# A change to a kernel

A Trainium2 kernel in raw Bass. Each change is traced through the code before it is run; then its result is given, and at the end why.

## The inputs

From the reference program:

~~~python
kernel_name = 'mk_gps_d1_gnn_r8_06b73c'
~~~

The reference program's inputs, by name, type and shape:

~~~text
x: float32 [12500, 256]
src: int32 [200000]
dst: int32 [200000]
L0_gnn_W: float32 [256, 256]
L0_gnn_att_src: float32 [4, 64]
L0_gnn_att_dst: float32 [4, 64]
L0_gnn_bias: float32 [256]
L0_mix_w_qkv: float32 [256, 768]
L0_mix_b_qkv: float32 [768]
L0_mix_kln_g: float32 [32]
L0_mix_kln_b: float32 [32]
L0_mix_vln_g: float32 [32]
L0_mix_vln_b: float32 [32]
L0_mix_w1: float32 [256, 256]
L0_mix_b1: float32 [256]
L0_mix_w2: float32 [256, 256]
L0_mix_b2: float32 [256]
L0_ffn_attention_mask: float32 [8, 1, 1, 512]
L0_ffn_wr: float32 [256, 1]
L0_ffn_br: float32 [1]
L0_ffn_w1: float32 [256, 1024]
L0_ffn_b1: float32 [1024]
L0_ffn_w2: float32 [1024, 256]
L0_ffn_b2: float32 [256]
~~~

## The kernel

This version passes the check below. Parts that the changes do not touch are left out, as marked.

~~~python
import numpy as np
import concourse.bass as bass
from concourse import mybir
from contextlib import ExitStack
FP32 = mybir.dt.float32
BF16 = mybir.dt.bfloat16
I32 = mybir.dt.int32
ALU = mybir.AluOpType
ACT = mybir.ActivationFunctionType
AX = mybir.AxisListType.X
P = 128
CT = 32
IT = 2
ACT_G = 2
W = 40
BIG = 1e38
PEN = 2.0 ** 125
FAR = 1e30
def ds(start, size):
    return bass.ds(start, size)
class Chain:
    def __init__(self, eng, sem, base=0):
        self.eng, self.sem, self.base, self.n = eng, sem, base, 0
    def __call__(self, ins):
        ins.then_inc(self.sem, 1)
        self.n += 1
        self.eng.wait_ge(self.sem, self.base + self.n)
def gps_kernel(nc, n_nodes, n_edges, x, src, dst, Wg, att_src, att_dst, g_bias, w_qkv, b_qkv, kln_g, kln_b,
               vln_g, vln_b, m_w1, m_b1, m_w2, m_b2, f_wr, f_br, f_w1, f_b1, f_w2, f_b2, out):
    D, HG, HM = 256, 4, 8
    CG, CM = D // HG, D // HM
    FH = 4 * D
    FC = FH // P
    NPAD = x.shape[0]
    NB = NPAD // P
    NP = NB // 2
    EP = src.shape[0]
    NT = EP // P
    ROW = D + 2 * HG
    TR = D + HG
    K_SEL = max(1, int(0.5 * n_nodes)) - 1
    NQ = -(-K_SEL // (2 * P))
    EPS = 1e-5
    TAIL = n_nodes - (NB - 1) * P
    IC = CT // IT
    KB = W + 2
    MAXT = n_edges // P + 1 + W + 2 * NB
    NPRX = -(-MAXT // (2 * CT))
    NIX = (2 * NPRX + 1) * IC
    NSX = (2 * NPRX + 2) * CT + W
    FIXED = (NP - 1) // 2
    RW = W + 2 * HG + 2
    GB = 7
    NGB = NB // GB
    SJ = 16
    HT = 4
    SORT_AT = 28
    DUMMY = float(NPAD)
# ... lines 59 to 61 left out
    with ctx:
        def sb(name, shape, dt=FP32):
            return ctx.enter_context(nc.sbuf_tensor(name, shape, dt))
        def sem(name):
            return ctx.enter_context(nc.semaphore(name))
        tab_d = nc.dram_tensor("tab_d", [NPAD + 1, TR], FP32).ap()
        xnT_d = nc.dram_tensor("xnT_d", [NP, P, 2 * 2 * P], FP32).ap()
        pair_d = nc.dram_tensor("pair_d", [EP + P, 2], I32).ap()
        rows_d = nc.dram_tensor("rows_d", [NPAD, RW], FP32).ap()
        accP_d = nc.dram_tensor("accP_d", [(NB + 2) * P, ROW], FP32).ap()
        z_d = nc.dram_tensor("z_d", [NPAD, D], FP32).ap()
        base_d = nc.dram_tensor("base_d", [NPAD, D], FP32).ap()
        perm_d = nc.dram_tensor("perm_d", [NPAD, 2], FP32).ap()
        bank = [ctx.enter_context(nc.psum_tensor(f"bank{i}", [P, 512], FP32)) for i in range(8)]
        accf = sb("acc", [P, (NB + 2) * ROW])[:, :]
        acc = accf.rearrange("p (b r) -> p b r", r=ROW)
        iota_f = sb("iota_f", [P, P])
        pcol = sb("pcol", [P, 1])
        ident = sb("ident", [P, P])
        ones = sb("ones", [P, P])
        stat = sb("stat", [P, NB, 2])
        wnode = sb("wnode", [P, NB])
        kvw = sb("kvw", [P, 2, 2 * D])
        bkv = sb("bkv", [P, 2 * D])
        valid_last = sb("valid_last", [P, 1])
        block_base = sb("block_base", [P, NB])
        pos_i = sb("pos_i", [P, NB], I32)
        nodeP = sb("nodeP", [P, NB + 1, 2 * HG + 2])
        sidxF = sb("sidxF", [P, NSX])
        penI = sb("penI", [P, NIX], BF16)
        itab = sb("itab", [1, NIX + NB + 4 * NPRX + 8], I32)
        FB0, ST0, MI0 = NIX, NIX + NB, NIX + NB + 4 * NPRX
        G = sb("G", [P, 2, CT, ROW])
        sidx = sb("sidx", [P, 2, CT], I32)
        rs = sb("rs", [P, 2, 16])
        zb = sb("zb", [P, P], BF16)
        shared = sb("shared", [P, 4 * D + 2 * D])
        kv = shared[:, 0:4 * D].rearrange("p (a n) -> p a n", a=2)
        xtk = shared[:, 4 * D:6 * D].rearrange("p (k n) -> p k n", k=2)
        sq = bank[0][:, :]
        NV = 2 * HG
        nv = sb("nv", [P, 2, IC, NV])
        WORK = 800
        work = sb("work", [P, WORK])
        o = [0]
        def piece(n, p=P):
            a = work[0:p, o[0]:o[0] + n]
            o[0] += n
            return a
        U1, U2, U4, U3 = CT * HG, IC * HG, HG, IC * HG
        U = piece(U1 + U2 + U4 + U3)
        We = piece(U1 + U2 + U4)
        GW = HG * (IC + 1)
        penF = piece(GW + 1)
        L0, fw, bw = piece(GW), piece(GW), piece(GW)
        mI = piece(IC * HG)
        sng = piece(1)
        assert o[0] <= WORK
        o[0] = 0
        hm, hs = piece(HG), piece(HG)
        hU = piece(HT * HG + 2 * HG)
        hW = piece(HT * HG + HG)
        hoff = piece(1)
        hval, hidxF = piece(HT), piece(HT)
        hsum = piece(ROW)
        tix, hidx = piece(1).bitcast(I32), piece(HT).bitcast(I32)
        hwin = piece(2 * HT).bitcast(I32)
        assert o[0] <= WORK
        Gf = G[:, :, :, :].rearrange("p a t r -> p (a t r)")
        stg = Gf[:, CT * ROW:CT * ROW + NB * W].rearrange("p (b w) -> p b w", w=W)
        go = [0]
        def gpiece(n):
            a = Gf[:, go[0]:go[0] + n]
            go[0] += n
            return a
# ... lines 137 to 145 left out
        row_out, dummy_ready, dummy_out = sem("row_out"), sem("dummy_ready"), sem("dummy_out")
        x_in = [sem("x_in0"), sem("x_in1")]
        vnm = sem("vnm")
        x_var, x_std, xn_ready, xn_T, xt_ready, xp_ready, row_ready = (
            sem("x_var"), sem("x_std"), sem("xn_ready"), sem("xn_T"), sem("xt_ready"), sem("xp_ready"), sem("row_ready"))
        vln = sem("vln")
        tab_out = [sem("tab_out0"), sem("tab_out1")]
        xt_out = [sem("xt_out0"), sem("xt_out1")]
        stg_in = [sem(f"stg_in{g}") for g in range(NB // 14)]
        node_in, flat_done, flat_step = sem("node_in"), sem("flat_done"), sem("flat_step")
        sidx_ready, nv_ready = sem("sidx_ready"), sem("nv_ready")
        rows_in = [sem("rows_in0"), sem("rows_in1")]
        u_ready, w_ready, g_ready, a_scaled = sem("u_ready"), sem("w_ready"), sem("g_ready"), sem("a_scaled")
        vfac = sem("vfac")
        xtk_in, oe_used, sum_added = sem("xtk_in"), sem("oe_used"), sem("sum_added")
        vck, vkv = sem("vck"), sem("vkv")
        kv_mm, kv_biased, kv_sq, kv_var, kv_std, kv_norm, kv_acc = (
            sem("kv_mm"), sem("kv_biased"), sem("kv_sq"), sem("kv_var"), sem("kv_std"), sem("kv_norm"), sem("kv_acc"))
        acc_out, acc_ready, own_in = sem("acc_out"), sem("acc_ready"), [sem("own_in0"), sem("own_in1")]
        vhv, vho, tix_ready, hwin_in, hidx_ready, hrow_in, hu_ready, hw_ready, heavy_done = (
            sem("vhv"), sem("vho"), sem("tix_ready"), sem("hwin_in"), sem("hidx_ready"), sem("hrow_in"), sem("hu_ready"),
            sem("hw_ready"), sem("heavy_done"))
        pace = sem("pace")
        mw_in, mw_pe, mw_dve = sem("mw_in"), sem("mw_pe"), sem("mw_dve")
        n_in = [sem("n_in0"), sem("n_in1")]
        h_mm, h_act, o_mm, e_out, rec_ready, u_scaled, t_ready, sc_ready, x_scaled, x_read = (
# ... lines 172 to 187 left out
        def settled(eng, semaphore, value):
            eng.wait_ge(semaphore, value)
            eng.sem_inc(pace, 1)
        def barrier(eng, n):
            eng.drain().then_inc(bar, 1)
            eng.wait_ge(bar, 5 * n)
# ... lines 194 to 204 left out
        pr_s, pr_d = gpiece(NT).bitcast(I32), gpiece(NT).bitcast(I32)
        assert go[0] <= 2 * CT * ROW
        ao = [0]
        def apiece(n):
            a = accf[:, ao[0]:ao[0] + n]
            ao[0] += n
            return a
# ... lines 212 to 261 left out
        def first_steps(eng, step):
            step(0, 0, 0)
            with eng.Fori(0, R2 - 1) as r:
                step(2 * r + 1, 1, r)
                step(2 * r + 2, 0, r + 1)
            step(NP - 2, 1, R2 - 1, True, False)
            step(NP - 1, 0, R2, False, False)
        def chunks(eng, tail_bound, body):
            with eng.Fori(0, FIXED) as r:
                body(2 * r, 0, r, True)
                body(2 * r + 1, 1, r, True)
            with eng.Fori(FIXED, tail_bound) as r:
                body(2 * r, 0, r, False)
                body(2 * r + 1, 1, r, False)
        go[0] = 0
        wq = gpiece(2 * D).rearrange("p (c n) -> p c n", c=2)
        wqT = gpiece(2 * D).rearrange("p (c n) -> p c n", c=2)
        kvd = gpiece(2 * P).rearrange("p (c n) -> p c n", c=2)
        m1T = gpiece(2 * D).rearrange("p (c n) -> p c n", c=2)
# ... lines 281 to 288 left out
        vrow = gpiece(2 * CM).rearrange("p (k n) -> p k n", k=2)
        svk = gpiece(4)
        mt1 = gpiece(P)
        mt2 = gpiece(P)
# ... lines 293 to 297 left out
        def two_slots():
            return gpiece(2 * 2 * D).rearrange("p (s t n) -> p s t n", s=2, t=2)
# ... lines 300 to 308 left out
        rec, wrc = (gpiece(4 * HG).rearrange("p (s t h) -> p s t h", s=2, t=2) for _ in range(2))
        assert go[0] <= 2 * CT * ROW
        def load_mix(sp):
            wv = w_qkv.rearrange("(c p) (h n) -> p c h n", p=P, h=HM)
# ... lines 313 to 324 left out
            for k, a in ((0, vln_g), (1, vln_b)):
                sp.dma_start(vrow[:, k, :], a[None, :].to_broadcast([P, CM])).then_inc(mw_in, 16)
            sp.dma_start(gbr, g_bias[None, :].to_broadcast([P, D])).then_inc(mw_in, 16)
            sp.dma_start(b2r, m_b2[None, :].to_broadcast([P, D])).then_inc(mw_in, 16)
            sp.dma_start(wrr, f_wr.rearrange("d o -> o d").to_broadcast([P, D])).then_inc(mw_in, 16)
            sp.dma_start(brc, f_br[None, :].to_broadcast([P, 1])).then_inc(mw_in, 16)
        MW = 16 * (4 + 2 * (1 + P // CM) + 2 * (P // CM) + 2 + 4)
        def mix_weights_dve(dve, lk):
            v = nc.vector
            dve.wait_ge(mw_in, MW)
            lk(v.tensor_scalar(b2r, b2r, -1.0, None, ALU.add))
            lk(v.memset(kvd, 0.0))
            v.sem_inc(mw_dve, 1)
            gain = vrow[:, None, 0, :].to_broadcast([P, P // CM, CM])
            bias = vrow[:, None, 1, :].to_broadcast([P, P // CM, CM])
            def hv(a):
                return a.rearrange("p (h n) -> p h n", n=CM)
            for c in (0, 1):
                lk(v.tensor_scalar(mt1, bank[5][:, c * P:c * P + P], kcol[:, 0:1], None, ALU.mult))
                lk(v.tensor_tensor(hv(mt1), hv(mt1), gain, ALU.mult))
                lk(v.tensor_scalar(mt2, bank[6][:, c * P:c * P + P], kcol[:, 1:2], None, ALU.mult))
                lk(v.tensor_tensor(hv(mt2), hv(mt2), gain, ALU.mult))
                lk(v.tensor_tensor(mt1, mt1, mt2, ALU.add))
                lk(v.tensor_scalar(svk[:, 0:1], bank[5][:, 256 + c:257 + c], kcol[:, 0:1], None, ALU.mult))
                lk(v.scalar_tensor_tensor(svk[:, 0:1], kcol[:, 1:2], float(n_nodes), svk[:, 0:1], ALU.mult, ALU.add))
                lk(v.tensor_scalar(hv(mt2), bias, svk[:, 0:1], None, ALU.mult))
                lk(v.tensor_tensor(mt1, mt1, mt2, ALU.add))
                for h in range(P // CM):
                    r = slice(h * CM, (h + 1) * CM)
                    lk(v.tensor_scalar(kvd[r, c, r], mt1[r, r], 1.0 / n_nodes, None, ALU.mult))
            v.sem_inc(mw_dve, 1)
            dve.wait_ge(mw_pe, 1)
            for c in (0, 1):
                lk(v.tensor_copy(wqT[:, c, :], bank[c][:, 0:D]))
            v.sem_inc(mw_dve, 1)
            dve.wait_ge(mw_pe, 2)
            for c in (0, 1):
                lk(v.tensor_copy(m1T[:, c, :], bank[3 + c][:, 0:D]))
                lk(v.tensor_tensor(m1T[:, c, c * P:c * P + P], m1T[:, c, c * P:c * P + P], ident[:, :], ALU.add))
                lk(v.tensor_copy(kqb[:, c:c + 1], bank[2][:, c:c + 1]))
            v.sem_inc(mw_dve, 1)
            dve.wait_ge(mw_pe, 3)
            for c in (0, 1):
                lk(v.tensor_copy(wm[:, c, :], bank[c][:, 0:D]))
                lk(v.tensor_tensor(bm[:, c:c + 1], bank[2][:, 4 + c:5 + c], b1m[:, c:c + 1], ALU.add))
        def mix_weights_pe(pe):
            te = nc.tensor
            pe.wait_ge(mw_dve, 1)
            for c in (0, 1):
                for k in (0, 1):
                    last = te.transpose(bank[c][:, k * P:k * P + P], wq[:, k, c * P:c * P + P], ident[:, :])
            last.then_inc(mw_pe, 1)
            pe.wait_ge(mw_dve, 3)
            for c in (0, 1):
                te.matmul(bank[3 + c][:, 0:D], kvd[:, c, :], wqT[:, c, :], start=True, stop=True)
                last = te.matmul(bank[2][:, c:c + 1], kvd[:, c, :], bq[:, c:c + 1], start=True, stop=True)
            last.then_inc(mw_pe, 1)
            pe.wait_ge(mw_dve, 4)
            for c in (0, 1):
                for k in (0, 1):
                    te.matmul(bank[c][:, 0:D], m1T[:, k, c * P:c * P + P], w1m[:, k, :], start=(k == 0), stop=(k == 1))
            for c in (0, 1):
                for k in (0, 1):
                    last = te.matmul(bank[2][:, 4 + c:5 + c], w1m[:, k, c * P:c * P + P], kqb[:, k:k + 1], start=(k == 0), stop=(k == 1))
            last.then_inc(mw_pe, 1)
        def node_loads(sp):
            def load(q, s):
                sp.dma_start(xl[:, s, :, :], x_v[ds(q, 1)].rearrange("a p t n -> p (a t) n")).then_inc(n_in[s], 16)
                sp.dma_start(xpl[:, s, :, :], tab_v[ds(q, 1)].rearrange("a p t n -> p (a t) n")[:, :, 0:D]).then_inc(n_in[s], 16)
                sp.dma_start(xtl[:, s, :, :], xnT_d[ds(q, 1)].rearrange("a p (k n) -> p (a k) n", k=2)).then_inc(n_in[s], 16)
            def store(q, s):
                settled(sp, b_ready, q + 3)
                for view, rows in ((z_v, zz), (base_v, bb), (out_v, bb)):
                    sp.dma_start(view[ds(q, 1)].rearrange("a p t n -> p (a t) n"), rows[:, s, :, :]).then_inc(b_out[s], 16)
            def step(q, s):
                settled(sp, h_mm, q + 1)
                settled(sp, t_ready, q + 1)
                settled(sp, x_scaled, q + 1)
                load(q + 2, s)
                store(q, s)
# ... lines 405 to 414 left out
        def node_steps(eng, step):
            with eng.Fori(0, R2 - 1) as r:
                step(2 * r, 0, r, True)
                step(2 * r + 1, 1, r, True)
            step(NP - 3, 0, R2 - 1, True)
            step(NP - 2, 1, R2 - 1, True, False)
            step(NP - 1, 0, R2, False, False)
        def heads(a):
            return a.rearrange("p t (h n) -> p t h n", h=HG)
        def wide(a):
            return a[:, :, :, None].to_broadcast([P, 2, HG, CG])
        def node_dve(dve):
            v = nc.vector
            KNA, KNB = 7, 9
# ... lines 429 to 441 left out
            def attention_of(q, s, r, ck):
                dve.wait_ge(n_in[s], 48 * r + 48)
                ck(v.tensor_tensor(heads(t1[:, s]), heads(xpl[:, s]), wide(wrc[:, s]), ALU.mult))
                dve.wait_ge(u_scaled, q + 1)
                ck(v.tensor_tensor(t1[:, s], t1[:, s], uu[:, s], ALU.add))
                v.sem_inc(t_ready, 1)
                assert ck.n == KNA, ck.n
# ... lines 449 to 486 left out
        def node_pool(pool):
# ... lines 488 to 490 left out
            def own_sums(q):
                for b in (2 * q, 2 * q + 1):
                    g.indirect_dma_start(out=acc[:, b, :], out_offset=None, in_=accP_d[0:NPAD],
                                         in_offset=bass.IndirectOffsetOnAxis(ap=pos_i[:, b:b + 1], axis=0)).then_inc(own_in[q % 2], 16)
            def scale_sums(q, s):
                pool.wait_ge(rec_ready, q + 1)
                pool.wait_ge(own_in[s], 32 * (q // 2) + 32)
                g.tensor_tensor(heads(uu[:, s]), heads(acc[:, ds(2 * q, 2), 0:D]), wide(rec[:, s]), ALU.mult).then_inc(vpl, 1)
                pool.wait_ge(vpl, q + 1)
                g.tensor_tensor(uu[:, s], uu[:, s], gbr[:, None, :].to_broadcast([P, 2, D]), ALU.add).then_inc(u_scaled, 1)
            def add_b2(q, s):
                pool.wait_ge(x_scaled, q + 1)
                g.tensor_tensor(t3[:, s], t3[:, s], b2r[:, None, :].to_broadcast([P, 2, D]), ALU.add).then_inc(x_ready, 1)
            def step(q, s, r, more, more2=True):
                if q + AHEAD < NP:
                    own_sums(q + AHEAD)
                if more:
                    scale_sums(q + 1, 1 - s)
                    add_b2(q + 1, 1 - s)
                pool.wait_ge(z_ready, q + 1)
                pool.wait_ge(b_out[s], 48 * r + 48)
                g.tensor_tensor(bb[:, s], x2[:, s], zz[:, s], ALU.add).then_inc(b_ready, 1)
            AHEAD = 2
# ... lines 514 to 519 left out
        def node_act(act):
# ... lines 521 to 523 left out
            def scale_x(q, s, r):
                act.wait_ge(n_in[s], 48 * r + 48)
                act.wait_ge(sc_ready, q + 1)
                act.wait_ge(x_read, q + 1)
                for t in (0, 1):
                    last = a.activation(t3[:, s, t, :], xl[:, s, t, :], ACT.Identity, bias=sc1[:, s, t, 0:1], scale=sc1[:, s, t, 1:2])
                last.then_inc(x_scaled, 1)
            def hidden(q):
                act.wait_ge(h_mm, q + 1)
                for k in (0, 1):
                    last = a.activation(hT[:, k, :], bank[0][:, k * D:k * D + D], ACT.Gelu, bias=bm[:, k:k + 1])
                last.then_inc(h_act, 1)
            def step(q, s, r, more, more2=True):
                if more:
                    hidden(q + 1)
                act.wait_ge(v_var, q + 1)
                a.activation(var2[:, 2:4], var2[:, 0:2], ACT.Sqrt).then_inc(v_std, 1)
                if more:
                    scale_x(q + 1, 1 - s, r + s)
                    exponent(q + 1, 1 - s)
            def exponent(q, s):
                act.wait_ge(t_ready, q + 1)
                a.activation(t2[:, s], t1[:, s], ACT.Exp).then_inc(e_out, 1)
            scale_x(0, 0, 0)
            hidden(0)
# ... lines 549 to 553 left out
            def up(q, s, r):
                pe.wait_ge(n_in[s], 48 * r + 48)
                for f in (0, 1):
                    for k in (0, 1):
                        last = te.matmul(bank[0][:, f * D:f * D + D], wm[:, k, f * P:f * P + P], xtl[:, s, k, :], start=(k == 0), stop=(k == 1))
                last.then_inc(h_mm, 1)
            def down(q, s):
                pe.wait_ge(x_read, q + 1)
                pe.wait_ge(h_act, q + 1)
                for t in (0, 1):
                    for k in (0, 1):
                        last = te.matmul(bank[3 + s][:, t * D:t * D + D], hT[:, k, t * P:t * P + P], w2m[:, k, :], start=(k == 0), stop=(k == 1))
                last.then_inc(o_mm, 1)
            def step(q, s, r, more, more2=True):
                if more:
                    down(q + 1, 1 - s)
                    if more2:
                        up(q + 2, s, r + 1)
# ... lines 572 to 589 left out
        def threshold_dve(dve, lk):
# ... lines 591 to 611 left out
            KTH = 9
# ... lines 613 to 666 left out
        def threshold_pe(pe):
            te = nc.tensor
            pe.wait_ge(cnt_ready, 1)
            te.matmul(bank[3][:, 0:1], ones[:, :], wcnt[:, 0:1], start=True, stop=True).then_inc(cnt_sum, 1)
            with pe.Fori(0, 15) as j:
                pe.wait_ge(cnt_ready, j + 2)
                te.matmul(bank[3][:, 0:3], ones[:, :], cnt3, start=True, stop=True).then_inc(cnt_sum, 1)
            pe.wait_ge(cnt_ready, 17)
            te.matmul(bank[3][:, 0:1], ones[:, :], wcnt[:, 0:1], start=True, stop=True).then_inc(cnt_sum, 1)
            pe.wait_ge(cnt_ready, 18)
            te.matmul(bank[4][:, 0:NB], ones[:, :], eqm, start=True, stop=True)
            te.matmul(bank[5][:, 0:NB], lower, eqm, start=True, stop=True)
            te.matmul(bank[3][:, 0:1], ones[:, :], wcnt[:, 0:1], start=True, stop=True).then_inc(cnt_sum, 1)
            pe.wait_ge(cnt_ready, 19)
            te.matmul(bank[4][:, 0:NB], ones[:, :], sel, start=True, stop=True)
# ... lines 682 to 693 left out
        def ffn_dma(sp):
            sp.dma_start(w1f, f_w1.rearrange("(k p) n -> p k n", p=P)).then_inc(f_in, 16)
            sp.dma_start(w2f, f_w2.rearrange("(k p) n -> p k n", p=P)).then_inc(f_in, 16)
            sp.dma_start(b1f, f_b1.rearrange("(k p) -> p k", p=P), allow_slow_non_contiguous=True).then_inc(f_in, 16)
            sp.dma_start(b2f, f_b2[None, :].to_broadcast([P, D])).then_inc(f_in, 16)
            sp.wait_ge(perm_out, 16 * NB)
            sp.dma_start(perm, perm_d[0:2 * NQ * P].rearrange("(t p) k -> p t k", p=P),
                         allow_slow_non_contiguous=True).then_inc(perm_in, 16)
        RF = (NQ - 1) // 2
        def rows_at(q, t):
            return bass.IndirectOffsetOnAxis(ap=perm[:, 2 * q + t, 0:1].bitcast(I32), axis=0)
# ... lines 705 to 709 left out
            def gather(rows, table, q, signal):
                for t in (0, 1):
                    g.indirect_dma_start(out=rows[:, q % 2, t, :], out_offset=None, in_=table, in_offset=rows_at(q, t)).then_inc(signal[q % 2], 16)
# ... lines 713 to 733 left out
        def ffn_pe(pe):
            te = nc.tensor
            pe.wait_ge(f_in, 64)
            def turn(q, s, u):
                pe.wait_ge(z_in[s], 32 * u + 32)
                if not isinstance(q, int) or q:
                    pe.wait_ge(zt_ready, q)
                for k in (0, 1):
                    for t in (0, 1):
                        last = te.transpose(bank[7][:, k * D + t * P:k * D + t * P + P], zl[:, s, t, k * P:k * P + P], ident[:, :])
                last.then_inc(z_turned, 1)
            def up(q, s, first=False):
                pe.wait_ge(zt_ready, q + 1)
                for j in range(FC // 2):
                    if not first:
                        pe.wait_ge(f_act, 4 * q - 3 + j)
                    for f in (2 * j, 2 * j + 1):
                        for k in (0, 1):
                            last = te.matmul(bank[j][:, (f % 2) * D:(f % 2) * D + D], w1f[:, k, f * P:f * P + P], zt[:, s, k, :],
                                             start=(k == 0), stop=(k == 1))
                    last.then_inc(f_up, 1)
            def down(q, s):
                pe.wait_ge(f_act, 4 * q + 4)
                for t in (0, 1):
                    for f in range(FC):
                        last = te.matmul(bank[5 + s][:, t * D:t * D + D], hf[:, s, f, t * P:t * P + P], w2f[:, f, :],
                                         start=(f == 0), stop=(f == FC - 1))
                last.then_inc(f_down, 1)
# ... lines 762 to 781 left out
            def body(q, s, first):
                for j in range(FC // 2):
                    act.wait_ge(f_up, 4 * q + j + 1)
                    if j == 0 and not first:
                        act.wait_ge(f_down, q - 1)
                    for f in (2 * j, 2 * j + 1):
                        last = a.activation(hf[:, s, f, :], bank[j][:, (f % 2) * D:(f % 2) * D + D], ACT.Gelu_apprx_tanh,
                                            bias=b1f[:, f:f + 1])
                    last.then_inc(f_act, 1)
# ... lines 791 to 796 left out
        def ffn_dve(dve, lk):
            v = nc.vector
            dve.wait_ge(f_in, 64)
            KFF = 3
            def keep_z(q, s):
                dve.wait_ge(z_turned, q + 1)
                if not isinstance(q, int) or q >= 2:
                    dve.wait_ge(f_up, 4 * q - 4)
                v.tensor_copy(zt[:, s], bank[7][:, :].rearrange("p (k n) -> p k n", k=2)).then_inc(zt_ready, 1)
# ... lines 806 to 826 left out
        def load_blocks(eng, kind, first, n):
            eng.sem_inc(pace, 1)
            _, regs = nc.values_load_multi_w_load_instructions(itab[0:1, ds(first, n)], engines=[kind], min_val=0, max_val=NB)
            return regs
        def load_limits(eng):
            eng.sem_inc(pace, 1)
            pairs = eng.value_load(itab[0:1, MI0:MI0 + 1], min_val=FIXED + 1, max_val=NPRX)
            return pairs
        def load_heavy(eng):
            eng.sem_inc(pace, 1)
            lo = eng.value_load(itab[0:1, MI0 + 1:MI0 + 2], min_val=0, max_val=NB)
            hi = eng.value_load(itab[0:1, MI0 + 2:MI0 + 3], min_val=1, max_val=NB + 1)
            n = eng.value_load(itab[0:1, MI0 + 3:MI0 + 4], min_val=1, max_val=EP)
            return lo, hi, n
# ... lines 841 to 848 left out
            def load_x(q, s):
                sp.dma_start(xin[:, s, :, :], x_v[q]).then_inc(x_in[s], 16)
# ... lines 851 to 860 left out
            def store(q, s, tick):
                settled(sp, row_ready, tick + 1)
                sp.dma_start(tab_v[q], xrow[:, s, :, 0:TR]).then_inc(tab_out[s], 16)
                sp.dma_start(xnT_d[q].rearrange("p (k n) -> p k n", k=2), xt[:, s, :, :]).then_inc(xt_out[s], 16)
# ... lines 865 to 884 left out
            def load_xt(q):
                sp.dma_start(xtk, xnT_d[ds(q, 1)].rearrange("a p (k n) -> p (a k) n", k=2)).then_inc(xtk_in, 16)
# ... lines 887 to 893 left out
            def store_block(b):
                n = nc.snap(stored, engines=[mybir.EngineType.SP], min_val=1, max_val=4 * NB)
                sp.dma_start(accP_v[ds(b, 1)].rearrange("a p r -> p (a r)"), acc[:, ds(b, 1), :].rearrange("p a r -> p (a r)")).then_inc(acc_out, 16)
                sp.reg_mov(stored, n + 1)
            def keep_sums(c, s, u, with_kv):
                if with_kv:
                    settled(sp, kv_mm, 2 * c + 4)
                    load_xt(c + 2)
                settled(sp, sum_added, IC * c + IC + 4)
                sp.wait_ge(acc_out, nc.snap(stored, engines=[mybir.EngineType.SP], min_val=1, max_val=4 * NB) * 16)
                sp.sem_inc(pace, 1)
                lo = sp.value_load(itab[0:1, ds(ST0 + 2 * c, 1)], min_val=0, max_val=NB + 1)
                hi = sp.value_load(itab[0:1, ds(ST0 + 2 * c + 1, 1)], min_val=1, max_val=NB + 2)
                with sp.Fori(lo, hi) as b:
                    b = nc.s_assert_within(b, 0, NB + 1, skip_runtime_bounds_check_because="block tables hold no other values")
                    store_block(b)
# ... lines 910 to 962 left out
            def gather(c, s, wait_free):
                pool.wait_ge(sidx_ready, c + 1)
                pool.sem_inc(pace, 1)
                for t in range(CT):
                    if wait_free and t % 4 == 0:
                        pool.wait_ge(oe_used, IC * (c - 2) + t // IT + 2)
                        pool.sem_inc(pace, 1)
                    g.indirect_dma_start(
                        out=G[:, s, t, 0:TR], out_offset=None, in_=tab_d,
                        in_offset=bass.IndirectOffsetOnAxis(ap=sidx[:, s, t:t + 1], axis=0)).then_inc(rows_in[s], 16)
# ... lines 973 to 1004 left out
        def _(dve):
# ... lines 1006 to 1059 left out
            def centre(dst_ap, raw):
                parts = raw.rearrange("p (h n) -> p h n", h=HM)
                for kind in (0, 1):
                    a = parts[:, :, CM * (1 + kind):CM * (2 + kind)]
                    m = wmean[:, 8 * kind:8 * kind + 8]
                    lk(v.tensor_reduce(m, a, AX, ALU.add))
                    lk(v.tensor_scalar(m, m, 1.0 / CM, None, ALU.mult))
                    lk(v.tensor_tensor(dst_ap[:, D * kind:D * (kind + 1)].rearrange("p (h n) -> p h n", h=HM), a,
                                       m[:, :, None].to_broadcast([P, HM, CM]), ALU.subtract))
            def stats(q, s, u):
                dve.wait_ge(x_in[s], 16 * u + 16)
                ln = Chain(dve, vln, 2 * q)
                for t in (0, 1):
                    last = v.bn_stats(bst[:, 6 * t:6 * t + 6], xin[:, s, t, :])
                ln(last)
                v.sem_inc(pace, 1)
                for t in (0, 1):
                    last = v.bn_aggr(mv[:, s, t, :], bst[:, 6 * t:6 * t + 6])
                ln(last)
                v.tensor_scalar(var[:, s, 0:2], mv[:, s, :, 1], EPS, None, ALU.add).then_inc(x_var, 1)
            def norm(q, s, first=False):
                dve.wait_ge(x_std, q + 1)
                Chain(dve, vnm, q)(v.reciprocal(mv[:, s, :, 1], var[:, s, 2:4]))
                if not first:
                    dve.wait_ge(xn_T, q - 1)
                v.tensor_copy(stat[:, ds(2 * q, 2), :], mv[:, s])
                for t in (0, 1):
                    last = v.tensor_scalar(xn[:, s, t, :], xin[:, s, t, :], mv[:, s, t, 0:1], mv[:, s, t, 1:2],
                                           ALU.subtract, ALU.mult)
                last.then_inc(xn_ready, 1)
            def of(a, k):
                return a[:, k * GB:k * GB + GB]
            def count_edges(k):
                dve.wait_ge(cnt_in[k % 2], 16 * GB * (k // 2 + 1))
                h3 = hit.rearrange("p (b e) -> p b e", b=GB)
                v.tensor_tensor(h3, cntw[:, k % 2], of(nval, k)[:, :, None].to_broadcast([P, GB, P]), ALU.is_lt).then_inc(cnt_used, 1)
                dve.wait_ge(cnt_used, k + 1)
                lk(v.tensor_reduce(of(cntF, k), h3, AX, ALU.add))
                v.tensor_tensor(of(rs_i, k), of(base128, k), of(cntF, k), ALU.add)
                v.tensor_tensor(rowN[:, k * GB:k * GB + GB, RW - 2], of(base128, k), of(cntF, k), ALU.add).then_inc(rs_ready, 1)
            def list_edges(k):
                dve.wait_ge(win_in[k % 2], 16 * GB * (k // 2 + 1))
                ok = hit[:, 0:GB * W].rearrange("p (b w) -> p b w", b=GB)
                lk(v.tensor_tensor(ok, win[:, k % 2, :, :, 1], of(nmatch, k)[:, :, None].to_broadcast([P, GB, W]), ALU.is_equal))
                v.scalar_tensor_tensor(ok, win[:, k % 2, :, :, 0], DUMMY, ok, ALU.subtract, ALU.mult).then_inc(win_used, 1)
                dve.wait_ge(win_used, k + 1)
                lk(v.tensor_scalar(rowN[:, k * GB:k * GB + GB, 0:W], ok, DUMMY, None, ALU.add))
                v.sem_inc(rows_done, 1)
            def degrees():
                v.sem_inc(ix_dve, 1)
# ... lines 1110 to 1174 left out
            def item_blocks():
                dve.wait_ge(ix_pe, 5)
                H = NIX // 2
# ... lines 1178 to 1229 left out
            u3 = U[:, U1 + U2 + U4:].rearrange("p (i h) -> p i h", h=HG)
            W1 = We[:, 0:U1].rearrange("p (t h) -> p t h", h=HG)
            W2 = We[:, U1:U1 + U2].rearrange("p (i h) -> p i h", h=HG)
            fac = We[:, U1 + U2:U1 + U2 + U4]
            L0h, fwh, bwh = (a.rearrange("p (h j) -> p h j", h=HG) for a in (L0, fw, bw))
            penFh = penF[:, 0:GW].rearrange("p (h j) -> p h j", h=HG)
            mI3 = mI.rearrange("p (i h) -> p i h", h=HG)
            mIh = mI.rearrange("p (i h) -> p h i", h=HG)
            def stage(c, s):
                v.tensor_copy(sidx[:, s, :], sidxF[:, ds(c * CT, CT)]).then_inc(sidx_ready, 1)
            dve.wait_ge(flat_done, 2)
            stage(0, 0)
# ... lines 1242 to 1250 left out
            def add_bias(q, t):
                if t == 0:
                    dve.wait_ge(kv_acc, q + 1)
                dve.wait_ge(kv_mm, 2 * q + t + 1)
                v.tensor_tensor(kv[:, t, :], bank[7][:, :], bkv[:, :], ALU.add).then_inc(kv_biased, 1)
            def reduce_squares(q, t, kk):
                dve.wait_ge(kv_sq, 2 * q + t + 1)
                kk(v.tensor_reduce(rs[:, t, :], sq.rearrange("p (g n) -> p g n", n=CM), AX, ALU.add))
                v.sem_inc(kv_var, 1)
                if t:
                    v.tensor_scalar(rs[:, :, :], rs[:, :, :], 1.0 / CM, EPS, ALU.mult, ALU.add).then_inc(kv_var, 1)
            def norm_kv(q, kk):
                dve.wait_ge(kv_std, q + 1)
                kk(v.tensor_scalar(sng, block_base[:, ds(2 * q + 1, 1)], pcol[:, :], float(n_nodes), ALU.add, ALU.is_lt))
                kk(v.reciprocal(rs[:, :, :], rs[:, :, :]))
                kk(v.tensor_scalar(rs[:, 1, :], rs[:, 1, :], sng, None, ALU.mult))
                for t in (0, 1):
                    last = v.tensor_tensor(kv[:, t, :].rearrange("p (g n) -> p g n", n=CM), kv[:, t, :].rearrange("p (g n) -> p g n", n=CM),
                                           rs[:, t, :][:, :, None].to_broadcast([P, 16, CM]), ALU.mult)
                last.then_inc(kv_norm, 1)
            KKV, KC = 5, 8
# ... lines 1272 to 1278 left out
            def weigh(c, s, ck):
                gs = G[:, s, :, D:TR]
                pair = gs.rearrange("p (i k) h -> p h i k", k=IT)
                self_, dst_ = nv[:, s, :, 0:HG], nv[:, s, :, HG:NV]
                v.tensor_copy(penFh[:, :, 1:], penI[:, None, ds(c * IC, IC)].to_broadcast([P, HG, IC]))
                ck(v.tensor_tensor(L0h[:, :, 1:], pair[:, :, :, 0], pair[:, :, :, 1], ALU.max))
                v.tensor_tensor_scan(fw, penF[:, 0:GW], L0, -PEN, ALU.add, ALU.max)
                ck(v.tensor_tensor_scan(bw[:, ::-1], penF[:, 1:GW + 1][:, ::-1], L0[:, ::-1], -PEN, ALU.add, ALU.max))
                ck(v.tensor_tensor(mIh, fwh[:, :, 1:], bwh[:, :, 1:], ALU.max))
                dve.wait_ge(nv_ready, c + 1)
                ck(v.tensor_tensor(mI3, mI3, self_, ALU.max))
                v.tensor_tensor(Uv, gs.rearrange("p (i k) h -> p i k h", k=IT), dst_[:, :, None, :].to_broadcast([P, IC, IT, HG]), ALU.add)
                v.tensor_tensor(u2, self_, dst_, ALU.add)
                ck(v.tensor_tensor(u4, L0h[:, :, 0], dst_[:, 0, :], ALU.add))
                ck(v.tensor_tensor(u3, mI3, dst_, ALU.add))
                v.tensor_copy(L0h[:, :, 0], mI3[:, IC - 1, :])
                ck(v.scalar_tensor_tensor(U, U, 0.2, U, ALU.mult, ALU.max))
                v.tensor_tensor(Uv, Uv, u3[:, :, None, :].to_broadcast([P, IC, IT, HG]), ALU.subtract)
                v.tensor_tensor(u2, u2, u3, ALU.subtract)
                ck(v.tensor_tensor(u4, u4, u3[:, 0, :], ALU.subtract))
                v.tensor_scalar(u4, u4, 0.0, None, ALU.min).then_inc(u_ready, 1)
            def scale_rows(c, s):
                dve.wait_ge(w_ready, c + 1)
                v.tensor_copy(G[:, s, :, D:TR], W1)
                own = G[:, s, :, TR:ROW].rearrange("p (i k) h -> p i k h", k=IT)[:, :, 0, :]
                v.scalar_tensor_tensor(own, penI[:, ds(c * IC, IC)][:, :, None].to_broadcast([P, IC, HG]), -1.0 / PEN, W2, ALU.mult, ALU.mult)
                gm = G[:, s, :, 0:D].rearrange("p t (h n) -> p t h n", h=HG)
                for k in range(CT // 4 - ACT_G):
                    q4 = slice(k * 4, k * 4 + 4)
                    v.tensor_tensor(gm[:, q4], gm[:, q4], W1[:, q4][:, :, :, None].to_broadcast([P, 4, HG, CG]), ALU.mult).then_inc(g_ready, 1)
            def rescale(c, b):
                fk = Chain(dve, vfac, 2 * c)
                dve.wait_ge(sum_added, IC * c + 4)
                am = acc[:, ds(b, 1), 0:D].rearrange("p a (h n) -> p (a h) n", h=HG)
                at = acc[:, ds(b, 1), D:ROW].rearrange("p a (k h) -> p (a k) h", h=HG)
                v.tensor_tensor(am, am, fac[:, :, None].to_broadcast([P, HG, CG]), ALU.mult).then_inc(vfac, 1)
                v.tensor_tensor(at, at, fac[:, None, :].to_broadcast([P, 2, HG]), ALU.mult).then_inc(vfac, 1)
                dve.wait_ge(vfac, 2 * c + 2)
            def add_sum(c, i, b):
                dve.wait_ge(sum_added, IC * c + i + 4)
                dve.wait_ge(oe_used, IC * c + i + 1)
                a = acc[:, ds(b, 1), :].rearrange("p a r -> p (a r)")
                v.tensor_tensor(a, a, bank[1 + i % 4][:, 0:ROW], ALU.add).then_inc(sum_added, 1)
            def edge_step(c, s, u, with_kv):
                at = load_blocks(dve, mybir.EngineType.DVE, c * IC, IC)
                q = c + 1
                ck, kk = Chain(dve, vck, KC * c), Chain(dve, vkv, KKV * q)
                if with_kv:
                    add_bias(q, 0)
                dve.wait_ge(rows_in[s], 16 * CT * u + 16 * CT)
                dve.wait_ge(flat_done, NB // 14)
                stage(c + 2, s)
                weigh(c, s, ck)
                if with_kv:
                    reduce_squares(q, 0, kk)
                    add_bias(q, 1)
                scale_rows(c, s)
                rescale(c, at[0])
                if with_kv:
                    reduce_squares(q, 1, kk)
                for i in range(IC):
                    add_sum(c, i, at[i])
                    if with_kv and i == 5:
                        norm_kv(q, kk)
                assert ck.n == KC, ck.n
                assert not with_kv or kk.n == KKV, kk.n
            pairs = load_limits(dve)
# ... lines 1346 to 1350 left out
            KHV, KHO = 17, 3
# ... lines 1352 to 1418 left out
        def _(act):
            a = nc.scalar
            def std(q, s):
                act.wait_ge(x_var, q + 1)
                a.activation(var[:, s, 2:4], var[:, s, 0:2], ACT.Sqrt).then_inc(x_std, 1)
            def turned(q, s, u):
                act.wait_ge(xn_T, q + 1)
                act.wait_ge(xt_out[s], 16 * u + 16)
                a.copy(xt[:, s, :, :], bank[3][:, :].rearrange("p (k n) -> p k n", k=2)).then_inc(xt_ready, 1)
            def rows(q, s, u):
                act.wait_ge(tab_out[s], 16 * u + 16)
                for t in (0, 1):
                    act.wait_ge(xp_ready, 2 * q + t + 1)
                    a.copy(xrow[:, s, t, 0:TR], bank[4 + t][:, 0:TR])
                    last = a.copy(rowN[:, ds(2 * q + t, 1), W:W + NV].rearrange("p a k -> p (a k)"), bank[4 + t][:, D:ROW])
                last.then_inc(row_ready, 1)
            def step(q, s, u, more=True, more2=True):
                rows(q, s, u)
                if more:
                    turned(q + 1, 1 - s, u + s)
                if more2:
                    std(q + 2, s)
            std(0, 0)
            std(1, 1)
            turned(0, 0, 0)
            first_steps(act, step)
            barrier(act, 1)
            fk = Chain(act, flat_step)
            for g in range(NB // 14):
                at = nc.values_load_multi_w_load_instructions(itab[0:1, FB0 + 14 * g:FB0 + 14 * g + 14], engines=[mybir.EngineType.Activation],
                                                              min_val=0, max_val=NSX - W)[1]
                act.wait_ge(stg_in[g], 16)
                for k in range(14):
                    fk(a.copy(sidxF[:, ds(at[k], W)], stg[:, 14 * g + k, :]))
                act.sem_inc(flat_done, 1)
            W1 = We[:, 0:U1].rearrange("p (t h) -> p t h", h=HG)
            def node_terms(c, s):
                at = load_blocks(act, mybir.EngineType.Activation, c * IC, IC)
                for i in range(IC):
                    last = a.copy(nv[:, s, i, :], nodeP[:, ds(at[i], 1), 0:NV].rearrange("p a k -> p (a k)"))
                last.then_inc(nv_ready, 1)
            def square(q, t):
                act.wait_ge(kv_biased, 2 * q + t + 1)
                act.wait_ge(kv_var, 3 * q + t + 1)
                a.activation(sq, kv[:, t, :], ACT.Square).then_inc(kv_sq, 1)
            def root(q):
                act.wait_ge(kv_var, 3 * q + 4)
                a.activation(rs[:, :, :], rs[:, :, :], ACT.Sqrt).then_inc(kv_std, 1)
            act.wait_ge(node_in, 16)
            act.sem_inc(pace, 1)
            node_terms(0, 0)
            square(0, 0)
            square(0, 1)
            root(0)
            def edge_act(c, s, u, with_kv):
                q = c + 1
                if with_kv:
                    square(q, 0)
                act.wait_ge(u_ready, c + 1)
                a.activation(We, U[:, 0:U1 + U2 + U4], ACT.Exp).then_inc(w_ready, 1)
                if with_kv:
                    square(q, 1)
                act.wait_ge(w_ready, c + 1)
                for t in range(CT - 4 * ACT_G, CT):
                    for h in range(HG):
                        g = G[:, s, t, h * CG:(h + 1) * CG]
                        last = a.activation(g, g, ACT.Copy, scale=W1[:, t, h:h + 1])
                last.then_inc(a_scaled, 1)
                if with_kv:
                    root(q)
                node_terms(c + 1, 1 - s)
            chunks(act, load_limits(act), edge_act)
            lo, hi, nwin = load_heavy(act)
            done = act.alloc_register("heavy_seen")
            act.reg_mov(done, 0)
            with act.Fori(lo, hi) as b:
                with act.Fori(0, nwin) as w:
                    n = nc.snap(done, engines=[mybir.EngineType.Activation], min_val=0, max_val=1 << 20)
                    act.wait_ge(hu_ready, n + 1)
                    a.activation(hW, hU[:, 0:HT * HG + HG], ACT.Exp).then_inc(hw_ready, 1)
                    act.reg_mov(done, n + 1)
            barrier(act, 2)
# ... lines 1501 to 1505 left out
        def _(pe):
            te = nc.tensor
            pe.wait_ge(ix_dve, 1)
            te.matmul(bank[0][:, 0:NB], ones[:, :], gsum, start=True, stop=False)
            for j in range(SJ):
                last = te.matmul(bank[0][:, 0:NB], under[:, j, :], same[:, j, :], start=False, stop=(j == SJ - 1))
            last.then_inc(ix_pe, 1)
            def next_starts():
                pe.wait_ge(ix_dve, 2)
                for at, vals in ((0, tileF), (P, cntF)):
                    te.matmul(bank[0][:, at:at + NB], shift, vals[:, 0:NB], start=True, stop=False)
                    last = te.matmul(bank[0][:, at:at + NB], wrap, vals[:, 1:NB + 1], start=False, stop=True)
                last.then_inc(ix_pe, 1)
            def bin_starts():
                pe.wait_ge(ix_dve, 3)
                te.matmul(bank[0][:, 256:256 + KB + 1], ones[:, :], Send, start=True, stop=True)
                te.matmul(bank[0][:, 320:320 + KB + 1], lowm, Send, start=True, stop=True).then_inc(ix_pe, 1)
            def block_starts():
                pe.wait_ge(ix_dve, 4)
                te.matmul(bank[0][:, 384:385 + NB], nbB, ltb, start=True, stop=True)
                te.matmul(bank[6][:, 0:1], incl, nbF_pe, start=True, stop=True)
                te.transpose(bank[6][0:1, P:2 * P], mxd_pe, ident[:, :]).then_inc(ix_pe, 1)
            def blocks_of_items():
                pe.wait_ge(ix_dve, 5)
                H = NIX // 2
                for a in (0, 1):
                    last = te.matmul(bank[1 + a][:, 0:H], ones[:, :], itemc[:, a * H:a * H + H], start=True, stop=True)
                last.then_inc(ix_pe, 1)
            nbF_pe, mxd_pe = bsmall[:, 3:4], bsmall[:, 4:5]
            def turn(q, s):
                pe.wait_ge(xn_ready, q + 1)
                for k in (0, 1):
                    for t in (0, 1):
                        last = te.transpose(bank[3][:, k * 256 + t * P:k * 256 + t * P + P], xn[:, s, t, k * P:k * P + P], ident[:, :])
                last.then_inc(xn_T, 1)
            def project(q, s):
                pe.wait_ge(xt_ready, q + 1)
                for t in (0, 1):
                    for k in (0, 1):
                        last = te.matmul(bank[4 + t][:, 0:ROW], xt[:, s, k, t * P:t * P + P], wcat[:, k, :], start=(k == 0), stop=(k == 1))
                    last.then_inc(xp_ready, 1)
            steps = {SORT_AT: next_starts, SORT_AT + 1: bin_starts, SORT_AT + 2: block_starts, SORT_AT + 3: blocks_of_items}
            turn(0, 0)
            for q in range(NP):
                if q:
                    pe.wait_ge(row_ready, q)
                project(q, q % 2)
                if q + 1 < NP:
                    turn(q + 1, (q + 1) % 2)
                if q in steps:
                    steps[q]()
            barrier(pe, 1)
            pe.sem_inc(sum_added, 4)
            pe.sem_inc(kv_acc, 1)
            for kbank in (5, 6):
                for z0 in range(0, 512, P):
                    last = te.matmul(bank[kbank][:, z0:z0 + P], zb[:, :], zb[:, :], start=True, stop=False, skip_group_check=True)
            def kv_product(q, t):
                if t:
                    pe.wait_ge(kv_biased, 2 * q + 1)
                else:
                    pe.wait_ge(xtk_in, 16 * q + 16)
                for k in (0, 1):
                    last = te.matmul(bank[7][:, :], xtk[:, k, t * P:t * P + P], kvw[:, k, :], start=(k == 0), stop=(k == 1))
                last.then_inc(kv_mm, 1)
            def kv_sums(q):
                pe.wait_ge(kv_norm, q + 1)
                for t in (0, 1):
                    for h2 in (0, 1):
                        te.matmul(bank[5][:, h2 * P:h2 * P + P], kv[:, t, h2 * P:h2 * P + P], kv[:, t, D + h2 * P:D + h2 * P + P],
                                  start=False, stop=False, skip_group_check=True)
                        te.matmul(bank[5][:, 256 + h2:257 + h2], kv[:, t, h2 * P:h2 * P + P], ones[:, 0:1],
                                  start=False, stop=False, skip_group_check=True)
                    last = te.matmul(bank[6][:, 0:D], ones[:, :], kv[:, t, D:2 * D], start=False, stop=False, skip_group_check=True)
                last.then_inc(kv_acc, 1)
            def sum_item(c, s, i):
                ng = CT // 4 - ACT_G
                if i % 2 == 0:
                    if i // 2 < ng:
                        pe.wait_ge(g_ready, ng * c + i // 2 + 1)
                    else:
                        pe.wait_ge(a_scaled, c + 1)
                pe.wait_ge(sum_added, IC * c + i + 1)
                for k in range(IT):
                    last = te.matmul(bank[1 + i % 4][:, 0:ROW], ident[:, :], G[:, s, i * IT + k, :], start=(k == 0), stop=(k == IT - 1))
                last.then_inc(oe_used, 1)
            def edge_pe(c, s, u, with_kv):
                q = c + 1
                if with_kv:
                    for t in (0, 1):
                        kv_product(q, t)
                for i in range(IC):
                    sum_item(c, s, i)
                if with_kv:
                    kv_sums(q)
# ... lines 1601 to 1614 left out
def kernel(**inputs):
    import concourse.bacc as bacc
    from concourse.bass_utils import run_bass_kernel_spmd
    nc = bacc.Bacc("TRN2", target_bir_lowering=False, num_devices=1)
    x = np.asarray(inputs["x"])
    src, dst = np.asarray(inputs["src"]), np.asarray(inputs["dst"])
    n, e = x.shape[0], src.shape[0]
    npad = -(-n // P) * P
    ep = -(-e // (P * CT)) * (P * CT)
    arrays = {"x_in": np.zeros((npad, x.shape[1]), x.dtype), "src_in": np.zeros((ep,), src.dtype),
              "dst_in": np.full((ep + 2,), npad - 1, dst.dtype)}
# ... lines 1626 to 1631 left out
    args = [nc.dram_tensor(k, a.shape, mybir.dt.from_np(a.dtype), kind="ExternalInput").ap() for k, a in arrays.items()]
    out = nc.dram_tensor("out", (npad, x.shape[1]), FP32, kind="ExternalOutput").ap()
# ... lines 1634 to 1637 left out
~~~

## The check

Each version is built for the chip and then run in the instruction-level simulator with its race detector on. The run must end, and the outputs must be finite and agree with the reference within bounds. A version can fail by a data race, a semaphore race, a deadlock, NaN or inf, wrong values, a read of memory that it has not written, or a refusal by the build. The simulator fills memory that was never written with NaN and refuses most reads of bytes that still belong to an earlier tile.

## Change 1, to the kernel above

~~~diff
--- before.py
+++ after.py
@@ -93,7 +93,7 @@
         FB0, ST0, MI0 = NIX, NIX + NB, NIX + NB + 4 * NPRX
         G = sb("G", [P, 2, CT, ROW])
         sidx = sb("sidx", [P, 2, CT], I32)
-        rs = sb("rs", [P, 2, 16])
+        rs = bank[6][:, 256:288].rearrange("p (t g) -> p t g", t=2)
         zb = sb("zb", [P, P], BF16)
         shared = sb("shared", [P, 4 * D + 2 * D])
         kv = shared[:, 0:4 * D].rearrange("p (a n) -> p a n", a=2)
@@ -110,7 +110,8 @@
             return a
         U1, U2, U4, U3 = CT * HG, IC * HG, HG, IC * HG
         U = piece(U1 + U2 + U4 + U3)
-        We = piece(U1 + U2 + U4)
+        We = bank[6][:, 0:U1 + U2 + U4]
+        Wa = piece(4 * ACT_G * HG)
         GW = HG * (IC + 1)
         penF = piece(GW + 1)
         L0, fw, bw = piece(GW), piece(GW), piece(GW)
@@ -155,7 +156,8 @@
         node_in, flat_done, flat_step = sem("node_in"), sem("flat_done"), sem("flat_step")
         sidx_ready, nv_ready = sem("sidx_ready"), sem("nv_ready")
         rows_in = [sem("rows_in0"), sem("rows_in1")]
-        u_ready, w_ready, g_ready, a_scaled = sem("u_ready"), sem("w_ready"), sem("g_ready"), sem("a_scaled")
+        u_ready, w_ready, wa_ready, g_ready, a_scaled = (
+            sem("u_ready"), sem("w_ready"), sem("wa_ready"), sem("g_ready"), sem("a_scaled"))
         vfac = sem("vfac")
         xtk_in, oe_used, sum_added = sem("xtk_in"), sem("oe_used"), sem("sum_added")
         vck, vkv = sem("vck"), sem("vkv")
@@ -334,7 +336,11 @@
             dve.wait_ge(mw_in, MW)
             lk(v.tensor_scalar(b2r, b2r, -1.0, None, ALU.add))
             lk(v.memset(kvd, 0.0))
+            for c in (0, 1):
+                lk(v.tensor_copy(svk[:, 2 + c:3 + c], bank[5][:, 258 + c:259 + c]))
+                lk(v.tensor_scalar(wqT[:, c, 0:P], ident[:, :], svk[:, 2 + c:3 + c], None, ALU.mult))
             v.sem_inc(mw_dve, 1)
+            dve.wait_ge(mw_pe, 1)
             gain = vrow[:, None, 0, :].to_broadcast([P, P // CM, CM])
             bias = vrow[:, None, 1, :].to_broadcast([P, P // CM, CM])
             def hv(a):
@@ -353,7 +359,6 @@
                     r = slice(h * CM, (h + 1) * CM)
                     lk(v.tensor_scalar(kvd[r, c, r], mt1[r, r], 1.0 / n_nodes, None, ALU.mult))
             v.sem_inc(mw_dve, 1)
-            dve.wait_ge(mw_pe, 1)
             for c in (0, 1):
                 lk(v.tensor_copy(wqT[:, c, :], bank[c][:, 0:D]))
             v.sem_inc(mw_dve, 1)
@@ -370,6 +375,8 @@
         def mix_weights_pe(pe):
             te = nc.tensor
             pe.wait_ge(mw_dve, 1)
+            for c in (0, 1):
+                te.matmul(bank[6][:, c * P:c * P + P], ones[:, :], wqT[:, c, 0:P], start=True, stop=True)
             for c in (0, 1):
                 for k in (0, 1):
                     last = te.transpose(bank[c][:, k * P:k * P + P], wq[:, k, c * P:c * P + P], ident[:, :])
@@ -1330,6 +1337,7 @@
                 stage(c + 2, s)
                 weigh(c, s, ck)
                 if with_kv:
+                    dve.wait_ge(w_ready, c + 1)
                     reduce_squares(q, 0, kk)
                     add_bias(q, 1)
                 scale_rows(c, s)
@@ -1451,7 +1459,8 @@
                 for k in range(14):
                     fk(a.copy(sidxF[:, ds(at[k], W)], stg[:, 14 * g + k, :]))
                 act.sem_inc(flat_done, 1)
-            W1 = We[:, 0:U1].rearrange("p (t h) -> p t h", h=HG)
+            Wa3 = Wa.rearrange("p (t h) -> p t h", h=HG)
+            own_u = slice((CT - 4 * ACT_G) * HG, U1)
             def node_terms(c, s):
                 at = load_blocks(act, mybir.EngineType.Activation, c * IC, IC)
                 for i in range(IC):
@@ -1476,13 +1485,14 @@
                     square(q, 0)
                 act.wait_ge(u_ready, c + 1)
                 a.activation(We, U[:, 0:U1 + U2 + U4], ACT.Exp).then_inc(w_ready, 1)
+                a.activation(Wa, U[:, own_u], ACT.Exp).then_inc(wa_ready, 1)
                 if with_kv:
                     square(q, 1)
-                act.wait_ge(w_ready, c + 1)
+                act.wait_ge(wa_ready, c + 1)
                 for t in range(CT - 4 * ACT_G, CT):
                     for h in range(HG):
                         g = G[:, s, t, h * CG:(h + 1) * CG]
-                        last = a.activation(g, g, ACT.Copy, scale=W1[:, t, h:h + 1])
+                        last = a.activation(g, g, ACT.Copy, scale=Wa3[:, t - (CT - 4 * ACT_G), h:h + 1])
                 last.then_inc(a_scaled, 1)
                 if with_kv:
                     root(q)
@@ -1557,9 +1567,8 @@
             barrier(pe, 1)
             pe.sem_inc(sum_added, 4)
             pe.sem_inc(kv_acc, 1)
-            for kbank in (5, 6):
-                for z0 in range(0, 512, P):
-                    last = te.matmul(bank[kbank][:, z0:z0 + P], zb[:, :], zb[:, :], start=True, stop=False, skip_group_check=True)
+            for z0 in range(0, 512, P):
+                last = te.matmul(bank[5][:, z0:z0 + P], zb[:, :], zb[:, :], start=True, stop=False, skip_group_check=True)
             def kv_product(q, t):
                 if t:
                     pe.wait_ge(kv_biased, 2 * q + 1)
@@ -1576,7 +1585,8 @@
                                   start=False, stop=False, skip_group_check=True)
                         te.matmul(bank[5][:, 256 + h2:257 + h2], kv[:, t, h2 * P:h2 * P + P], ones[:, 0:1],
                                   start=False, stop=False, skip_group_check=True)
-                    last = te.matmul(bank[6][:, 0:D], ones[:, :], kv[:, t, D:2 * D], start=False, stop=False, skip_group_check=True)
+                        last = te.matmul(bank[5][:, 258 + h2:259 + h2], kv[:, t, D + h2 * P:D + h2 * P + P], ones[:, 0:1],
+                                         start=False, stop=False, skip_group_check=True)
                 last.then_inc(kv_acc, 1)
             def sum_item(c, s, i):
                 ng = CT // 4 - ACT_G
~~~

### Trace

1. The diff, in order.
 - `rs` moves from SBUF to `bank[6][:, 256:288]`.
 - `We` moves from `work` to `bank[6][:, 0:196]` (U1=128, U2=64, U4=4). A new 32-column `Wa` goes into `work`.
 - A new semaphore `wa_ready`.
 - `mix_weights_dve` copies columns 258 and 259 of bank 5 to `svk[:, 2:4]`, builds diagonals in `wqT[:, c, 0:P]`, and takes its `mw_pe` 1 wait earlier.
 - `mix_weights_pe` multiplies `ones` by those diagonals into bank 6.
 - `edge_step` gains `dve.wait_ge(w_ready, c + 1)` before `reduce_squares(q, 0, kk)`.
 - ACT gets `Wa3`, `own_u` and a second Exp; its row scaling reads `Wa3`.
 - PE zeroes bank 5 only, and `kv_sums` writes the v sums to bank 5 columns 258 and 259.

2. Space and shapes. `piece` offsets: U 260, Wa 32 (to 292), penF 69, three of 68, mI 64, sng 1, total 630, below 800. `own_u` = 96..128, 32 wide, which matches `Wa`. Rows t=24..31 map to `Wa3` rows 0..7. In bank 6, columns 0..195 and 256..287 are disjoint and inside 512. `rs` is viewed [P, 2, 16], as before.

3. Operand legality. The Trainium skill's PSUM page allows VectorE at most one tensor input from PSUM, bars GpSimd, and wants 4-byte writes. In `scale_rows`, the copy reads W1; the `own` instruction reads `penI` (SBUF) and W2; the gm products read gm (SBUF) and W1. `rescale` reads acc and `fac`. `norm_kv` reads kv and `rs`, with `sng` from SBUF. `reduce_squares` reads `sq` (bank 0) and writes `rs`. Each has at most one PSUM tensor input, and all PSUM writes are fp32. The printed Pool code touches neither `We` nor `rs`; part of Pool's code is left out.

4. Can ACT and VectorE meet in bank 6? That page makes any two engines in one bank and quadrant a collision, whatever the columns. Take c=0, q=1. ACT's accesses are the Exp into `We` and `root(1)`. The Exp waits `u_ready` 1, which the last instruction of `weigh` raises. VectorE's next bank 6 access is `reduce_squares(1, 0)`, now after `w_ready` 1, which the Exp raises on completion. Without kv, `scale_rows` holds the same wait. The new wait is what separates the two.

5. Does `root` meet W1, W2 or `fac` reads? `root(q)` waits `kv_var` 3q+4. Each q adds 3: one at t=0, two at t=1. `square(0, 0)` needs 1 already, so the waits imply an earlier increment in lines left out; 3q+4 is then the last t=1 instruction. For q=1 that is 7. VectorE issues `scale_rows` and `rescale` before `reduce_squares(q, 1)`, and `rescale` waits `vfac` 2c+2. After the final `kv_var`, VectorE does only `add_sum` on banks 1..4 until `norm_kv` waits `kv_std` q+1. ACT's row scaling reads SBUF `Wa`, not bank 6. No overlap.

6. Does the next Exp meet `norm_kv` or late We reads? At c=1 it needs `u_ready` 2, raised at the end of weigh(1), behind norm_kv(1) on VectorE's strict FIFO, with `ck` completion waits between. At the last chunk there is no later Exp. Before c=0, `root(0)` precedes the first Exp on ACT, and the start-up VectorE calls for q=0 are partly left out; `u_ready` 1 comes from weigh(0), and the call of norm_kv(0) is not shown.

7. Does PE use bank 6 in the edge phase? `block_starts` writes it, before `barrier(pe, 1)`, which drains. The zeroing loop and `kv_sums` no longer name it. PE's printed edge writes are banks 1..4, 5 and 7.

8. The second Exp reads U after `w_ready` has risen. Could weigh(c+1) overwrite U under it? VectorE's `add_sum(c, 15)` waits `oe_used` 16c+16. PE's items 12..15 wait `a_scaled` c+1, and ACT raises that after scaling, which waits `wa_ready` c+1, which the second Exp raises. weigh(c+1) is issued after that, so it is ordered at every chunk. In the edge phase `Wa` is rewritten only by ACT, behind its own reads through `a_scaled`, `oe_used` and `u_ready`. The first `Wa` read has its completion wait.

9. Could the added wait hang? For c=0: VectorE does add_bias(1,0), weigh and `u_ready` 1, then waits `w_ready`. ACT needs `kv_biased` 3 and `kv_var` 4 for square(1,0), both from earlier VectorE work, then `u_ready` 1. It runs the Exp with nothing further needed from VectorE. After that square(1,1) waits for `kv_biased` 4 and `kv_var` 5, which VectorE supplies once released. No cycle, at a middle chunk either. Only ACT raises and waits `wa_ready`.

10. The new sums. `kv[:, t, D+h2*P : ...]` is lhsT and `ones[:, 0:1]` is rhs, so column 258+h2 holds the per-feature v sums on partitions. The zeroing of all 512 columns of bank 5 remains: its last `start=True` clears the bits of earlier columns while their data is zero, so overwrite and add both start from zero. Columns 256..259 do not overlap. `last` is the h2=1, t=1 v sum, the final matmul, so `kv_acc` covers the group.

11. The mix phase. `svk` has 4 columns, so 2 and 3 fit; printed uses elsewhere are column 0. The diagonal is ident times `svk[:, 2+c]`, each behind an `lk` wait. PE computes out[p, j] = sum over k of 1 * ident[k, j] * sv[k] = sv[j], replicated on all partitions, exactly what the old `ones` by v product gave in bank 6 columns 0..255. This equals the old value up to fp32 order.

12. Ordering there. PE waits `mw_dve` 1, after the diagonals. Both matmuls precede the transposes that raise `mw_pe` 1; the TensorE page states matmuls complete in program order. VectorE reads bank 6 only after `mw_pe` 1, and rewrites `wqT` later still. `mw_dve` still counts 1, 2, 3, 4, matching PE's waits of 1, 3, 4. PE's `mw_dve` 1 needs nothing from the moved wait, so no cycle. While PE writes banks 6, 0 and 1, VectorE stands at the wait.

13. Heavy phase aliases. `hsum` (61..325) and `hwin` (to 338) now lie over `Wa` and `penF`. Their last printed edge reads come before VectorE's final `oe_used` waits. VectorE's and Pool's heavy bodies are left out; nothing printed places a writer earlier.

14. Weighing: no fault follows from the printed lines. The riskiest access is VectorE's `rs` write in the bank where ACT's Exp writes `We`, closed by `dve.wait_ge(w_ready, c + 1)`; next is the late U read by the second Exp, closed through `a_scaled` and `oe_used`. The residual doubt is in the left-out start-up and heavy lines. The forecast is a pass.

Verdict before the run: it passes the check (chance of passing: 87 in 100).

### Result

The version passed the check. It also gave the right result on a Trainium2 chip.

## Why change 1 passed

A near version failed with a data race:

~~~text
PsumBankConflict: PSUM bank conflict (core 0): Activation WRITE(bank6) and the earlier PE WRITE(bank6) both use PSUM bank 6, partitions 0-31, and nothing orders them: the earlier instruction is PE instruction #2650 and engine Activation is only synchronized with PE instructions through #2640.
Prior Instruction I-12603 :  PE Matmult out=[dt.float32@bank6_set:[[512, 128], [1, 256]]] in=[dt.float32@shared_set+768:[[1536, 128], [1, 256]], dt.float32@ones_set:[[128, 128], [1, 128]]] start_tensor_calc=False stop_tensor_calc=False tile_size=(128, 128) tile_position=(0, 0)  update:S[kv_acc]++1
[cut]
~~~

From that version to this one (the hunks that bear on the fault; 3 others are left out):

~~~diff
--- before.py
+++ after.py
@@ -94,5 +94,5 @@
         G = sb("G", [P, 2, CT, ROW])
         sidx = sb("sidx", [P, 2, CT], I32)
-        rs = bank[5][:, 384:416].rearrange("p (t g) -> p t g", t=2)
+        rs = bank[6][:, 256:288].rearrange("p (t g) -> p t g", t=2)
         zb = sb("zb", [P, P], BF16)
         shared = sb("shared", [P, 4 * D + 2 * D])
@@ -111,5 +111,5 @@
         U1, U2, U4, U3 = CT * HG, IC * HG, HG, IC * HG
         U = piece(U1 + U2 + U4 + U3)
-        We = bank[6][:, D:D + U1 + U2 + U4]
+        We = bank[6][:, 0:U1 + U2 + U4]
         Wa = piece(4 * ACT_G * HG)
         GW = HG * (IC + 1)
@@ -1333,4 +1338,5 @@
                 weigh(c, s, ck)
                 if with_kv:
+                    dve.wait_ge(w_ready, c + 1)
                     reduce_squares(q, 0, kk)
                     add_bias(q, 1)
@@ -1562,7 +1568,6 @@
             pe.sem_inc(sum_added, 4)
             pe.sem_inc(kv_acc, 1)
-            for kbank in (5, 6):
-                for z0 in range(0, 512, P):
-                    last = te.matmul(bank[kbank][:, z0:z0 + P], zb[:, :], zb[:, :], start=True, stop=False, skip_group_check=True)
+            for z0 in range(0, 512, P):
+                last = te.matmul(bank[5][:, z0:z0 + P], zb[:, :], zb[:, :], start=True, stop=False, skip_group_check=True)
             def kv_product(q, t):
                 if t:
@@ -1581,5 +1586,6 @@
                         te.matmul(bank[5][:, 256 + h2:257 + h2], kv[:, t, h2 * P:h2 * P + P], ones[:, 0:1],
                                   start=False, stop=False, skip_group_check=True)
-                    last = te.matmul(bank[6][:, 0:D], ones[:, :], kv[:, t, D:2 * D], start=False, stop=False, skip_group_check=True)
+                        last = te.matmul(bank[5][:, 258 + h2:259 + h2], kv[:, t, D + h2 * P:D + h2 * P + P], ones[:, 0:1],
+                                         start=False, stop=False, skip_group_check=True)
                 last.then_inc(kv_acc, 1)
             def sum_item(c, s, i):
~~~

It holds because PE no longer writes bank 6 in the printed edge phase. `kv_sums` now sends the v sums to `bank[5][:, 258 + h2:259 + h2]`, and the zeroing loop covers bank 5 only.

In the near version the `kv_sums` matmul wrote `bank[6][:, 0:D]` while `We` sat at `bank[6][:, D:D + U1 + U2 + U4]`. Those columns are disjoint, but the bank and partitions are the same. The message names PE I-12603: 256 columns of bank 6, input `shared_set+768` (`kv` at t=1, offset D), raising `kv_acc`. The Activation instruction is not named; the Exp into `We` is the likely one, since `rs` was in bank 5. With kv, `add_bias(q, 0)` waits `kv_acc` before `weigh` raises `u_ready`, so the unordered Exp is likely in a chunk without kv.

The deciding rule, from the Trainium skill's PSUM page and the message, counts a bank and quadrant, not columns.

ACT and VectorE already shared bank 6 in the near version, where VectorE read `We` behind `w_ready`; moving `rs` beside `We` adds VectorE's `rs` accesses and ACT's `root` to that bank. `dve.wait_ge(w_ready, c + 1)` orders the Exp before `reduce_squares(q, 0, kk)`; that line's absence with this layout is not run.

The trace in hindsight. The forecast was right. Step 7 decided the hazard that the near version met: no printed PE edge write remains in bank 6. Steps 4 to 6 closed the new ACT and VectorE sharing. One detail in step 8 is false: "PE's items 12..15 wait `a_scaled`". With ng = 6 and `if i % 2 == 0`, only items 12 and 14 wait; 13 and 15 follow in PE order, so its conclusion stands. The other counts hold: 630 columns of `work`, `kv_var` 7 for `root(1)`, `hwin` ending at 338. Step 13, and the start-up part of step 6, rested on left-out lines; the simulator and chip passes settle those doubts for this run.

To carry over. When activation scratch moves into a PSUM bank, list every engine that still touches that bank and quadrant, whatever the columns, and find a wait for each pair, including the loop trips that skip the step holding the usual wait.
